# A change to a kernel

A Trainium2 kernel in Tile. Each change is traced through the code before it is run; then its result is given, and at the end why.

## The reference

~~~python
import numpy as np
import jax
import jax.numpy as jnp
def _softmax(x, axis=-1):
    return jax.nn.softmax(x, axis=axis)
def _gelu(x):
    return jax.nn.gelu(x, approximate=True)
def _silu(x):
    return jax.nn.silu(x)
def _sigmoid(x):
    return jax.nn.sigmoid(x)
def _layernorm(x, axis=-1, eps=1e-05):
    m = jnp.mean(x, axis=axis, keepdims=True)
    v = jnp.var(x, axis=axis, keepdims=True)
    return (x - m) / jnp.sqrt(v + eps)
def _scatter_add(tgt, idx, src, axis=0):
    return tgt.at[idx].add(src)
def _segment_sum(src, seg, n):
    return jax.ops.segment_sum(src, seg, n)
kernel_name = 'mk_prb_d1_jaxref_r4_f2f730'
def setup_inputs(seed: int=0):
    np.random.seed(seed)
    _w = jnp.asarray
    def _L0_attn_setup():
        import jax, jax.numpy as jnp
        import numpy as np
        D_MODEL = 256
        N_HEADS = 16
        HEAD_DIM = D_MODEL // N_HEADS
        ROPE_BASE = 10000.0
        def _rope(q, k):
            S, Dh = (q.shape[1], q.shape[-1])
            inv_freq = 1.0 / ROPE_BASE ** (jnp.arange(0, Dh, 2, dtype=jnp.float32) / Dh)
            t = jnp.arange(S, dtype=jnp.float32)
            freqs = jnp.outer(t, inv_freq)
            emb = jnp.concatenate([freqs, freqs], axis=-1)
            cos = jnp.cos(emb)[None, :, None, :]
            sin = jnp.sin(emb)[None, :, None, :]
            def rotate_half(v):
                v1, v2 = (v[..., :Dh // 2], v[..., Dh // 2:])
                return jnp.concatenate([-v2, v1], axis=-1)
            return (q * cos + rotate_half(q) * sin, k * cos + rotate_half(k) * sin)
        key = jax.random.key(seed)
        ks = jax.random.split(key, 5)
        B, S = (1, 1024)
        scale = 1.0 / np.sqrt(D_MODEL)
        x = jax.random.normal(ks[0], (B, S, D_MODEL), dtype=jnp.float32)
        Wq = jax.random.normal(ks[1], (D_MODEL, D_MODEL), dtype=jnp.float32) * scale
        Wk = jax.random.normal(ks[2], (D_MODEL, D_MODEL), dtype=jnp.float32) * scale
        Wv = jax.random.normal(ks[3], (D_MODEL, D_MODEL), dtype=jnp.float32) * scale
        Wo = jax.random.normal(ks[4], (D_MODEL, D_MODEL), dtype=jnp.float32) * scale
        return {'x': x, 'Wq': Wq, 'Wk': Wk, 'Wv': Wv, 'Wo': Wo}
    _L0_attn_in = _L0_attn_setup()
    def _L0_ffn_setup():
        import jax, jax.numpy as jnp
        import numpy as np
        TOPK = 4
        key = jax.random.key(seed)
        ks = jax.random.split(key, 9)
        B, T, D = (4, 512, 256)
        E, H = (32, 128)
        HS = H * TOPK
        s = lambda k, shape, fan: jax.random.normal(k, shape, dtype=jnp.float32) / np.sqrt(fan)
        return {'x': jax.random.normal(ks[0], (B, T, D), dtype=jnp.float32), 'router_w': s(ks[1], (E, D), D), 'router_bias': jnp.zeros((E,), dtype=jnp.float32), 'gate_w': s(ks[2], (E, H, D), D), 'up_w': s(ks[3], (E, H, D), D), 'down_w': s(ks[4], (E, D, H), H), 'sgate_w': s(ks[5], (HS, D), D), 'sup_w': s(ks[6], (HS, D), D), 'sdown_w': s(ks[7], (D, HS), HS)}
    _L0_ffn_in = _L0_ffn_setup()
    _d = {'L0_attn_x': _L0_attn_in['x'], 'L0_attn_Wq': _L0_attn_in['Wq'], 'L0_attn_Wk': _L0_attn_in['Wk'], 'L0_attn_Wv': _L0_attn_in['Wv'], 'L0_attn_Wo': _L0_attn_in['Wo'], 'L0_ffn_router_w': _L0_ffn_in['router_w'], 'L0_ffn_router_bias': _L0_ffn_in['router_bias'], 'L0_ffn_gate_w': _L0_ffn_in['gate_w'], 'L0_ffn_up_w': _L0_ffn_in['up_w'], 'L0_ffn_down_w': _L0_ffn_in['down_w'], 'L0_ffn_sgate_w': _L0_ffn_in['sgate_w'], 'L0_ffn_sup_w': _L0_ffn_in['sup_w'], 'L0_ffn_sdown_w': _L0_ffn_in['sdown_w']}
    _x0 = _d['L0_attn_x']
    _d['L0_attn_x'] = jax.random.normal(jax.random.fold_in(jax.random.key(seed), 1), (16, 512, 256), dtype=_x0.dtype)
    del _x0
    return _d
def reference(L0_attn_x, L0_attn_Wq, L0_attn_Wk, L0_attn_Wv, L0_attn_Wo, L0_ffn_router_w, L0_ffn_router_bias, L0_ffn_gate_w, L0_ffn_up_w, L0_ffn_down_w, L0_ffn_sgate_w, L0_ffn_sup_w, L0_ffn_sdown_w):
    def _L0_attn_ref(x, Wq, Wk, Wv, Wo):
        import jax, jax.numpy as jnp
        import numpy as np
        D_MODEL = 256
        N_HEADS = 16
        HEAD_DIM = D_MODEL // N_HEADS
        ROPE_BASE = 10000.0
        def _rope(q, k):
            S, Dh = (q.shape[1], q.shape[-1])
            inv_freq = 1.0 / ROPE_BASE ** (jnp.arange(0, Dh, 2, dtype=jnp.float32) / Dh)
            t = jnp.arange(S, dtype=jnp.float32)
            freqs = jnp.outer(t, inv_freq)
            emb = jnp.concatenate([freqs, freqs], axis=-1)
            cos = jnp.cos(emb)[None, :, None, :]
            sin = jnp.sin(emb)[None, :, None, :]
            def rotate_half(v):
                v1, v2 = (v[..., :Dh // 2], v[..., Dh // 2:])
                return jnp.concatenate([-v2, v1], axis=-1)
            return (q * cos + rotate_half(q) * sin, k * cos + rotate_half(k) * sin)
        B, S, _ = x.shape
        H, Dh = (N_HEADS, HEAD_DIM)
        q = (x @ Wq.T).reshape(B, S, H, Dh)
        k = (x @ Wk.T).reshape(B, S, H, Dh)
        v = (x @ Wv.T).reshape(B, S, H, Dh)
        q, k = _rope(q, k)
        scale = 1.0 / np.sqrt(Dh)
        scores = jnp.einsum('bqhd,bkhd->bhqk', q, k) * scale
        causal = jnp.triu(jnp.ones((S, S), dtype=bool), k=1)
        scores = jnp.where(causal, -jnp.inf, scores)
        attn = jax.nn.softmax(scores, axis=-1)
        out = jnp.einsum('bhqk,bkhd->bqhd', attn, v).reshape(B, S, H * Dh)
        return out @ Wo.T
    def _L0_ffn_ref(x, router_w, router_bias, gate_w, up_w, down_w, sgate_w, sup_w, sdown_w):
        import jax, jax.numpy as jnp
        import numpy as np
        TOPK = 4
        B, T, D = x.shape
        flat = x.reshape(B * T, D)
        logits = flat.astype(jnp.float32) @ router_w.T + router_bias
        scores = jax.nn.softmax(logits, axis=-1)
        topk_scores, topk_idx = jax.lax.top_k(scores, TOPK)
        topk_scores = topk_scores / jnp.clip(topk_scores.sum(axis=-1, keepdims=True), 1e-12, None)
        h = jax.nn.silu(jnp.einsum('nd,ehd->neh', flat, gate_w)) * jnp.einsum('nd,ehd->neh', flat, up_w)
        expert_out = jnp.einsum('neh,edh->ned', h, down_w)
        sel = jnp.take_along_axis(expert_out, topk_idx[:, :, None], axis=1)
        out = (sel * topk_scores.astype(flat.dtype)[:, :, None]).sum(axis=1)
        out = out + jax.nn.silu(flat @ sgate_w.T) * (flat @ sup_w.T) @ sdown_w.T
        return out.reshape(B, T, D)
    x = L0_attn_x
    xn = _layernorm(x, axis=-1)
    x = x + _L0_attn_ref(xn, L0_attn_Wq, L0_attn_Wk, L0_attn_Wv, L0_attn_Wo) + _L0_ffn_ref(xn, L0_ffn_router_w, L0_ffn_router_bias, L0_ffn_gate_w, L0_ffn_up_w, L0_ffn_down_w, L0_ffn_sgate_w, L0_ffn_sup_w, L0_ffn_sdown_w)
    return x
_drawn_inputs = setup_inputs
def setup_inputs(seed=0):
    import zlib
    import numpy as np
    out = dict(_drawn_inputs(seed))
    spreads = {'L0_ffn_router_bias': (0.0, 0.1)}
    factors = {}
    for name, (base, spread) in spreads.items():
        noise = np.random.default_rng([zlib.crc32(name.encode()), seed]).standard_normal(out[name].shape)
        drawn = base * np.exp(spread * noise) if base else spread * noise
        out[name] = jnp.asarray(drawn.astype(out[name].dtype))
    for name, factor in factors.items():
        out[name] = (out[name] * factor).astype(out[name].dtype)
    return out
~~~

## The kernel

This version passes the check below. Parts that the changes do not touch are left out, as marked.

~~~python
from contextlib import ExitStack
import numpy as np
import concourse.bass as bass
import concourse.tile as tile
from concourse import mybir
from concourse._compat import with_exitstack
from concourse.ap import dram_disjoint_views
from concourse.masks import make_identity
F32 = mybir.dt.float32
BF16 = mybir.dt.bfloat16
F16 = mybir.dt.float16
I32 = mybir.dt.int32
U32 = mybir.dt.uint32
AF = mybir.ActivationFunctionType
ALU = mybir.AluOpType
AX = mybir.AxisListType
PSUM = bass.MemoryType.PSUM
DRAM = bass.MemoryType.DRAM
P = 128
B, S, D = 16, 512, 256
NT = S // P
T = B * NT
NH, DH, HP = 16, 16, 32
NC = NH * HP // P
E, H, TOPK = 32, 128, 4
HS = H * TOPK
HB = 128
BLK, BC = 2 * HB, 2
NBLK = -(-((B * S * TOPK + E * (HB - 1)) // HB) // 2)
NJ = -(-NBLK // P)
KMAX = B * S // HB
XROWS = NBLK * BLK + E * HB
NVIEWS = 8
EPS = 1e-5
MASKED = -1e30
LOWEST = -3e38
ROPE_BASE = 10000.0
LAG = 10
ROUNDS = B * 2 * 10
BLOCKS_Q = [[(0, 3, 0)], [(0, 2, 0), (0, 0, 384)], [(0, 1, 0), (1, 1, 256)], [(1, 3, 0)], [(1, 2, 0), (1, 0, 384)]]
BLOCKS_K = [[(0, 0, 0)], [(0, 1, 0), (0, 3, 384)], [(0, 2, 0), (1, 2, 256)], [(1, 0, 0)], [(1, 1, 0), (1, 3, 384)]]
PLACE_K = {(c, k): (j, col) for j, blocks in enumerate(BLOCKS_K) for c, k, col in blocks}
R_ROUTED = 2 * B + 1
R_SCATTER = R_ROUTED + 3
R_MOE = 130
R_LAST = 302
N_FIRST, N_LATE = 6, 4
W_AT, E_AT, ID_AT, ROW = D, D + TOPK, D + 2 * TOPK, D + 2 * TOPK + 1
@with_exitstack
def block_kernel(ctx: ExitStack, tc, x, wqkv, wo, rope, rw, rb, wexp, sg, su, sd, out):
    nc = tc.nc
    ctx.enter_context(tc.manual_schedule())
    const = ctx.enter_context(tc.tile_pool(name="const", bufs=1))
    dram = ctx.enter_context(tc.tile_pool(name="dram", bufs=1, space=DRAM))
    xs = dram.tile([XROWS, ROW], F32, tag="xs", name="xs")
    moe = [dram.tile([B * S + P, D], F32, tag=f"moe{c}", name=f"moe{c}") for c in range(BC)]
    xt_d = dram.tile([B, P, 2, S], F32, tag="xt_d", name="xt_d")
    xn_d = dram.tile([B, P, NT, ROW], F32, tag="xn_d", name="xn_d")
    att_d = dram.tile([B, 2, P, 2, D], F32, tag="att_d", name="att_d")
    ps_q = ctx.enter_context(tc.tile_pool(name="ps_q", bufs=1, space=PSUM))
    ps_k = ctx.enter_context(tc.tile_pool(name="ps_k", bufs=1, space=PSUM))
    ps_o = ctx.enter_context(tc.tile_pool(name="ps_o", bufs=1, space=PSUM))
    psum = ctx.enter_context(tc.tile_pool(name="psum", bufs=3, space=PSUM))
    x_v = x.rearrange("b (i p) d -> b p i d", p=P)
    out_v = out.rearrange("b (i p) d -> b p i d", p=P)
    moe_v = [m[: B * S, :].rearrange("(b i p) d -> b p i d", b=B, p=P) for m in moe]
    ident = const.tile([P, P], F32, tag="ident", name="ident")
    make_identity(nc, ident)
    causal = const.tile([P, S], BF16, tag="causal", name="causal")
    nc.gpsimd.memset(causal, 0.0)
    nc.gpsimd.affine_select(
        out=causal[:, S - P :], in_=causal[:, S - P :], compare_op=ALU.is_ge, fill=MASKED, base=0,
        pattern=[[-1, P]], channel_multiplier=1,
    )
    junk = const.tile([P, S], BF16, tag="junk", name="junk")
    tri = const.tile([P, P], BF16, tag="tri", name="tri")
    ones = const.tile([P, P], BF16, tag="ones", name="ones")
    nc.gpsimd.memset(ones, 1.0)
    nc.gpsimd.affine_select(
        out=tri, in_=ones, compare_op=ALU.is_gt, fill=0.0, base=0,
        pattern=[[1, P]], channel_multiplier=-1,
    )
    rw_sb = const.tile([P, 2, E], F32, tag="rw", name="rw_sb")
    rb_sb = const.tile([P, E], F32, tag="rb", name="rb_sb")
    nc.scalar.dma_start(rw_sb, rw.rearrange("(c p) e -> p c e", p=P))
    nc.scalar.dma_start(rb_sb, rb.partition_broadcast(P))
    sg_sb = const.tile([P, 2, HS], F32, tag="sg", name="sg_sb")
    su_sb = const.tile([P, 2, HS], F32, tag="su", name="su_sb")
    sd_sb = const.tile([P, HS // P, D], F32, tag="sd", name="sd_sb")
# ... lines 90 to 92 left out
    wqkv_sb = const.tile([P, 2, 3 * D], F32, tag="wqkv", name="wqkv_sb")
    wo_sb = const.tile([P, 2, D], F32, tag="wo", name="wo_sb")
    rope_sb = const.tile([P, NT, 2, DH // 2], F32, tag="rope", name="rope_sb")
# ... lines 96 to 98 left out
    pos = const.tile([P, T, TOPK], I32, tag="pos", name="pos")
    gaps = const.tile([P, E], I32, tag="gaps", name="gaps")
    where = const.tile([P, NJ, BC], I32, tag="where", name="where")
    def bank(shape, name):
        return psum.tile(shape, F32, tag="m", name=name)
    fixed = ctx.enter_context(tc.tile_pool(name="afix", bufs=1))
    qk = [fixed.tile([P, 2 * NH, HP], F32, tag=f"qk{i}", name=f"qk{i}") for i in range(2)]
    va = [
        [fixed.tile([P, NH, HP], F32, tag=f"va{s}{i}", name=f"va{s}{i}") for i in range(NT)]
        for s in range(2)
    ]
    top = [
        [fixed.tile([P, P], F32, tag=f"top{c}{i}", name=f"top{c}{i}") for i in range(NT)]
# ... lines 112 to 114 left out
    def fetch(b):
        axts[b] = fixed.tile([P, 2, S], F32, tag="axt", name=f"axt_{b}", bufs=1)
        nc.sync.dma_start(axts[b], xt_d[b])
    def constant_heads(i):
        nc.vector.memset(qk[i], 0.0)
        nc.vector.memset(qk[i][:, NH:, DH : DH + 1], -1.0)
    def constant_values(s):
        for i in range(NT):
            nc.gpsimd.memset(va[s][i], 0.0)
            nc.gpsimd.memset(va[s][i][:, :, DH : DH + 1], 1.0)
    def constant_maxima():
        for c in range(2):
            for i in range(NT):
                nc.gpsimd.memset(top[c][i], 0.0)
    work = ctx.enter_context(tc.tile_pool(name="awork", bufs=2))
    stages = {}
    def open_pool(name):
        stages[name] = ctx.enter_context(ExitStack())
        return stages[name].enter_context(tc.tile_pool(name=name, bufs=2, side="right"))
    stores = []
    def half(v, b, i2):
        return v[b][:, 2 * i2 : 2 * i2 + 2, :]
    def issue_stores():
        for dst, tile in stores:
            nc.sync.dma_start(dst, tile)
        stores.clear()
    def load_sum(pool, user, b, i2, att=True):
        parts = []
        for k in range(BC + att):
            tag = f"{user}{k}"
            parts.append(
                pool.tile([P, 2, D], F32, tag=tag, name=f"{tag}_{b}_{i2}", bufs=2 if k else 3)
            )
            nc.sync.dma_start(parts[k], half(moe_v[k], b, i2) if k < BC else att_d[b, i2])
        return parts
    def shared_steps(pool, b, i2, late, sums):
        name = f"{b}_{i2}"
        hold = {}
        def load():
            hold["xt"] = pool.tile([P, 2, 2 * P], F32, tag="sxt", name=f"sxt_{name}", bufs=2)
            nc.sync.dma_start(hold["xt"], xt_d[b][:, :, 2 * i2 * P : 2 * (i2 + 1) * P])
        def gate_up(m):
            if m == 2 and late:
                hold["parts"] = load_sum(sums(), "late", b, i2)
            elif m == 2:
                hold["xr"] = pool.tile([P, 2, D], F32, tag="sxr", name=f"sxr_{name}", bufs=2)
                nc.sync.dma_start(hold["xr"], half(x_v, b, i2))
            if m == 0:
                hold["h"] = pool.tile([P, HS // P, 2 * P], F32, tag="hs", name=f"hs_{name}", bufs=2)
            ps = bank([P, 2, 2 * P], f"psgu_{name}_{m}")
            for u, w in ((0, sg_sb), (1, su_sb)):
                for c in range(2):
                    nc.tensor.matmul(
                        ps[:, u, :], lhsT=w[:, c, m * P : (m + 1) * P], rhs=hold["xt"][:, c, :],
                        start=(c == 0), stop=(c == 1),
                    )
            glu(pool, hold["h"][:, m, :], ps, f"s{name}_{m}")
        def down():
            hold["py"] = bank([P, 2, D], f"psd_{name}")
            down_half(0)
        def down_half(il):
            for m in range(HS // P):
                nc.tensor.matmul(
                    hold["py"][:, il, :], lhsT=hold["h"][:, m, il * P : (il + 1) * P],
                    rhs=sd_sb[:, m, :], start=(m == 0), stop=(m == HS // P - 1),
                )
            if il == 0 and late:
                hold["xr"], *parts = hold["parts"]
                for part in parts:
                    nc.vector.tensor_tensor(hold["xr"], hold["xr"], part, ALU.add)
            if il == 1:
                nc.vector.tensor_tensor(hold["xr"], hold["xr"], hold["py"], ALU.add)
                stores.append((half(out_v if late else moe_v[0], b, i2), hold["xr"]))
        return (
            load,
            [lambda m=m: gate_up(m) for m in range(HS // P)],
            [down, lambda: down_half(1)],
        )
    def glu(pool, dst, ps, name):
        th = pool.tile([P, 2 * P], F32, tag="th", name=f"th_{name}", bufs=2)
        nc.scalar.activation(th, ps[:, 0, :], AF.Tanh, scale=0.5)
        gs = pool.tile([P, 2 * P], F32, tag="gs", name=f"gs_{name}", bufs=2)
        nc.vector.scalar_tensor_tensor(gs, th, 1.0, ps[:, 0, :], ALU.add, ALU.mult)
        nc.vector.scalar_tensor_tensor(dst, gs, 0.5, ps[:, 1, :], ALU.mult, ALU.mult)
    def interleaved_shared(pool, halves, late=False, sums=None):
        made = [shared_steps(pool, b, i2, late, sums) for b, i2 in halves]
        out = []
        for n in range(len(made) + 1):
            dn = made[n - 1][2] if n else []
            gu = made[n][1] if n < len(made) else []
            if gu:
                def begin(n=n):
                    for m in (0, 1) if n == 0 else (n + 1,):
                        if m < len(made):
                            made[m][0]()
                    made[n][1][0]()
                out.append((1.7, begin))
                out.append((1.7, gu[1]))
            if dn:
                out.append((1.7, dn[0]))
            if gu:
                out.append((1.7, gu[2]))
            if dn:
                out.append((1.7, dn[1]))
            if gu:
                out.append((1.7, gu[3]))
        return out
    late_halves = [(b, 1) for b in range(B // 2 - N_LATE, B // 2)]
    early_halves = [(b, i2) for b in range(B) for i2 in range(2) if (b, i2) not in late_halves]
    epool = open_pool("early")
    lpool = open_pool("norm")
    ids = epool.tile([P, T + 1], I32, tag="ids", name="ids", bufs=1)
    nc.gpsimd.iota(ids, pattern=[[P, T + 1]], base=0, channel_multiplier=1)
    iota_e = epool.tile([P, E], F32, tag="iota_e", name="iota_e", bufs=1)
    nc.gpsimd.iota(
        iota_e, pattern=[[1, E]], base=0, channel_multiplier=0,
        allow_small_or_imprecise_dtypes=True,
    )
    power = epool.tile([P, NT], F32, tag="power", name="power", bufs=1)
    nc.gpsimd.memset(power, -0.5)
    cum = [epool.tile([P, E], BF16, tag=f"cum{k}", name=f"cum{k}", bufs=1) for k in range(2)]
    nc.gpsimd.memset(cum[0], 0.0)
    chosen_e = epool.tile([P, T, TOPK], F32, tag="chosen_e", name="chosen_e", bufs=1)
    ranks = epool.tile([P, T, E], F32, tag="ranks", name="ranks", bufs=1)
    xin, xns, xts, logits, chosen, before, wts = {}, {}, {}, {}, {}, {}, {}
    def one_hot(pool, b):
        hot = pool.tile([P, NT, TOPK, E], BF16, tag="hot", name=f"hot_{b}", bufs=1)
        nc.vector.tensor_tensor(
            hot,
            chosen_e[:, b * NT : (b + 1) * NT, :].unsqueeze(3).to_broadcast([P, NT, TOPK, E]),
            iota_e.unsqueeze(1).unsqueeze(1).to_broadcast([P, NT, TOPK, E]),
            ALU.is_equal,
        )
        return hot
    def load(b):
        xin[b] = lpool.tile([P, NT, D], F32, tag="xin", name=f"xin_{b}")
        nc.sync.dma_start(xin[b], x_v[b])
    def norm(b):
        bn = lpool.tile([P, NT, 6], F32, tag="bn", name=f"bn_{b}")
        mv = lpool.tile([P, NT, 2], F32, tag="mv", name=f"mv_{b}")
        for i in range(NT):
            nc.vector.bn_stats(bn[:, i, :], xin[b][:, i, :])
            nc.vector.bn_aggr(mv[:, i, :], bn[:, i, :])
        rs = lpool.tile([P, NT], F32, tag="rs", name=f"rs_{b}")
        nc.gpsimd.tensor_scalar_add(rs, mv[:, :, 1], EPS)
        nc.gpsimd.tensor_tensor(rs, rs, power, ALU.pow)
        xn = lpool.tile([P, NT, ROW], F32, tag="xn", name=f"xn_{b}", bufs=3)
        for i in range(NT):
            nc.gpsimd.tensor_scalar(
                xn[:, i, :D], xin[b][:, i, :], mv[:, i, 0:1], rs[:, i : i + 1],
                ALU.subtract, ALU.mult,
            )
        nc.gpsimd.tensor_copy(
            xn[:, :, ID_AT].bitcast(I32), ids[:, b * NT : (b + 1) * NT]
        )
        xns[b] = xn
        if (b, 1) in late_halves:
            nc.sync.dma_start(half(moe_v[0], b, 1), xin[b][:, 2:4, :])
    def turn(b, c):
        if c == 0:
            xts[b] = lpool.tile([P, 2, S], F32, tag="xt", name=f"xt_{b}")
        pt = bank([P, S], f"ptx_{b}_{c}")
        for i in range(NT):
            nc.tensor.transpose(
                pt[:, i * P : (i + 1) * P], xns[b][:, i, c * P : (c + 1) * P], ident
            )
        nc.scalar.copy(xts[b][:, c, :], pt)
        nc.scalar.dma_start(xt_d[b][:, c, :], xts[b][:, c, :])
    def route(b):
        pl = bank([P, P], f"pl_{b}")
        for c in range(2):
            for i in range(NT):
                nc.tensor.matmul(
                    pl[i * E : (i + 1) * E, :], lhsT=rw_sb[:, c, :],
                    rhs=xts[b][:, c, i * P : (i + 1) * P],
                    start=(c == 0), stop=(c == 1), skip_group_check=True,
                )
        lt = lpool.tile([P, P], F32, tag="lt", name=f"lt_{b}", bufs=2)
        nc.scalar.copy(lt, pl)
        logits[b] = lt
    def choose(b):
        ts = slice(b * NT, (b + 1) * NT)
        pl = bank([P, NT, E], f"plt_{b}")
        nc.tensor.transpose(pl.rearrange("p i e -> p (i e)"), logits.pop(b), ident)
        lg = lpool.tile([P, NT, E], F32, tag="lg", name=f"lg_{b}")
        nc.vector.tensor_tensor(
            lg, pl, rb_sb.unsqueeze(1).to_broadcast([P, NT, E]), ALU.add
        )
        idx8 = lpool.tile([P, NT, 8], U32, tag="idx8", name=f"idx8_{b}")
        top8 = lpool.tile([P, NT, 8], F32, tag="top8", name=f"top8_{b}")
        for i in range(NT):
            nc.vector.max(top8[:, i, :], lg[:, i, :])
            nc.vector.max_index(idx8[:, i, :], top8[:, i, :], lg[:, i, :])
        nc.vector.tensor_copy(chosen_e[:, ts, :], idx8[:, :, :TOPK])
        nc.gpsimd.tensor_copy(xns[b][:, :, E_AT : E_AT + TOPK], chosen_e[:, ts, :])
        hot = one_hot(lpool, b)
        wt = wts[b] = lpool.tile([P, NT, TOPK], F32, tag="wt", name=f"wt_{b}")
        nc.vector.tensor_tensor(
            wt, top8[:, :, :TOPK], top8[:, :, 0:1].to_broadcast([P, NT, TOPK]), ALU.subtract
        )
        nc.scalar.activation(wt, wt, AF.Exp)
        two = lpool.tile([P, NT, 2, E], BF16, tag="two", name=f"two_{b}")
        nc.gpsimd.tensor_tensor(two, hot[:, :, 0:2, :], hot[:, :, 2:4, :], ALU.add)
        ch = chosen[b] = lpool.tile([P, NT, E], BF16, tag="chosen", name=f"chosen_{b}")
        nc.gpsimd.tensor_tensor(ch, two[:, :, 0, :], two[:, :, 1, :], ALU.add)
        bf = before[b] = lpool.tile([P, NT, E], BF16, tag="before", name=f"before_{b}")
        nc.gpsimd.tensor_copy(bf[:, 0, :], cum[b % 2])
        for i in range(NT):
            nc.gpsimd.tensor_tensor(
                bf[:, i + 1, :] if i + 1 < NT else cum[(b + 1) % 2],
                bf[:, i, :], ch[:, i, :], ALU.add,
            )
    def rank(b):
# ... lines 328 to 333 left out
        ssum = lpool.tile([P, NT], F32, tag="ssum", name=f"ssum_{b}")
# ... lines 335 to 342 left out
    empty = epool.tile([P, ROW], F32, tag="empty", name="empty", bufs=1)
    nc.vector.memset(empty, 0.0)
    nc.gpsimd.tensor_copy(empty[:, ID_AT : ID_AT + 1].bitcast(I32), ids[:, T : T + 1])
    none = epool.tile([P, D], F32, tag="none", name="none", bufs=1)
# ... lines 347 to 350 left out
    def made(shape, name, dtype=F32):
        return epool.tile(shape, dtype, tag=name, name=name, bufs=1)
    total, nblk, tokens_end = made([P, E], "total"), made([P, E], "nblk"), made([P, E], "tokens_end")
    ends = [made([P, E], f"ends{k}") for k in range(2)]
    def count():
        pc = bank([P, E], "pc")
        nc.tensor.matmul(pc, lhsT=ones, rhs=cum[B % 2], start=True, stop=True)
        nc.vector.tensor_copy(total, pc)
    def half_blocks():
# ... lines 360 to 364 left out
        over = pools["rows"].tile([P, E, KMAX], BF16, tag="over", name="over", bufs=1)
# ... lines 366 to 374 left out
        step = 1
# ... lines 376 to 387 left out
    def place(b):
# ... lines 389 to 391 left out
        at = pool.tile([P, NT, E], F32, tag="at", name=f"at_{b}", bufs=1)
# ... lines 393 to 395 left out
        picked = pool.tile([P, NT, TOPK, E], F32, tag="picked", name=f"picked_{b}", bufs=1)
# ... lines 397 to 399 left out
        posf = pool.tile([P, NT, TOPK], F32, tag="posf", name=f"posf_{b}", bufs=2)
        nc.vector.tensor_reduce(posf, picked, AX.X, ALU.add)
        nc.vector.tensor_copy(pos[:, ts, :], posf)
    def reload(b):
        rows[b] = pools["rows"].tile([P, NT, ROW], F32, tag="rows", name=f"rows_{b}", bufs=3)
        nc.sync.dma_start(rows[b], xn_d[b])
        waiting.extend(
            (i * TOPK + j, pos[:, b * NT + i, j : j + 1], rows[b][:, i, :])
            for i in range(NT) for j in range(TOPK)
        )
    def scatter(most):
        for _ in range(min(most, len(waiting))):
            n, index, row = waiting.pop(0)
            nc.gpsimd.indirect_dma_start(
                out=views[n % NVIEWS],
                out_offset=bass.IndirectOffsetOnAxis(ap=index, axis=0),
                in_=row,
                in_offset=None,
            )
    def scatter_empty():
        waiting.extend((e, gaps[:, e : e + 1], empty) for e in range(E))
    def block_tables():
        iota_h, iota_r, iota_n = made([P, NJ * BC], "iota_h"), made([P, E], "iota_r"), made([P, 1], "iota_n")
# ... lines 423 to 432 left out
        def empty_rows():
            at, is_empty = made([P, E], "at"), made([P, E], "is_empty")
            nc.vector.tensor_scalar(at, ends[0], float(HB), iota_n, ALU.mult, ALU.add)
            nc.vector.tensor_tensor(is_empty, at, tokens_end, ALU.is_ge)
            nc.vector.tensor_tensor(at, at, iota_r, ALU.subtract)
            nc.vector.tensor_tensor(at, at, is_empty, ALU.mult)
            nc.vector.tensor_tensor(at, at, iota_r, ALU.add)
            nc.vector.tensor_copy(gaps, at)
        def experts():
            past = made([P, NJ * BC, E], "past")
            nc.vector.tensor_tensor(
                past,
                ends[0].unsqueeze(1).to_broadcast([P, NJ * BC, E]),
                iota_h.unsqueeze(2).to_broadcast([P, NJ * BC, E]),
                ALU.is_le,
            )
            exp_h = made([P, NJ * BC], "exp_h")
            nc.vector.tensor_reduce(exp_h, past, AX.X, ALU.add)
            nc.vector.tensor_scalar_min(exp_h, exp_h, float(E - 1))
            nc.vector.tensor_copy(where.rearrange("p j c -> p (j c)"), exp_h)
        return [empty_rows, experts]
    def on_sync(ap, most):
        _, values = nc.values_load_multi_w_load_instructions(
            ap, engines=[mybir.EngineType.SP], min_val=0, max_val=most,
            skip_runtime_bounds_check_because="a count cut to the last expert's number",
        )
        return values
    def clear_rows(n):
        nc.sync.dma_start(xs[n * HB : (n + 1) * HB, :], empty)
    def clear(n):
        m = moe[1] if n < T // 4 else moe[n - T // 4]
        n = min(n, T // 4)
        r = 4 if n < T // 4 else 1
        nc.sync.dma_start(
            m[n * 4 * P : (n * 4 + r) * P, :].rearrange("(p r) d -> p r d", p=P),
            none.unsqueeze(1).to_broadcast([P, r, D]),
        )
    def expert_steps(pool):
        w, xb, xt, ht, wrow, ybs, who = {}, {}, {}, {}, {}, {}, {}
        def fetch_rows(n):
            xb[n] = pool.tile([P, BC, ROW], F32, tag="xb", name=f"xb_{n}", bufs=5)
            nc.sync.dma_start(
                xb[n], xs[n * BLK : (n + 1) * BLK, :].rearrange("(c p) d -> p c d", p=P)
            )
        def fetch(n):
            w[n] = pool.tile([P, BC, 3 * D + 1], F32, tag="w", name=f"w_{n}", bufs=4)
            for c, e in enumerate(on_sync(where[n % P : n % P + 1, n // P, :], E - 1)):
                nc.sync.dma_start(w[n][:, c, :], wexp[bass.ds(e * P, P), :])
        def turned(n):
            pt = bank([P, 2, BLK], f"pxt_{n}")
            rows = xb[n]
            for c in range(BC):
                for dc in range(2):
                    nc.tensor.transpose(
                        pt[:, dc, c * P : (c + 1) * P], rows[:, c, dc * P : (dc + 1) * P], ident
                    )
            xt[n] = pool.tile([P, 2, BLK], F32, tag="xbt", name=f"xbt_{n}", bufs=2)
            nc.scalar.copy(xt[n], pt)
        def gate_up(n):
            pg = bank([P, 2, BLK], f"pg_{n}")
            rows = xt.pop(n)
            for u in range(2):
                for c in range(BC):
                    for dc in range(2):
                        at = (2 * u + dc) * H
                        nc.tensor.matmul(
                            pg[:, u, c * HB : (c + 1) * HB], lhsT=w[n][:, c, at : at + H],
                            rhs=rows[:, dc, c * HB : (c + 1) * HB],
                            start=(dc == 0), stop=(dc == 1),
                        )
            ht[n] = pool.tile([P, BLK], F32, tag="ht", name=f"ht_{n}", bufs=3)
            glu(pool, ht[n], pg, f"e{n}")
            four = pool.tile([P, BC, TOPK], F32, tag="four", name=f"four_{n}", bufs=2)
            for c in range(BC):
                nc.vector.scalar_tensor_tensor(
                    four[:, c, :], xb[n][:, c, E_AT : E_AT + TOPK], w[n][:, c, 3 * D :],
                    xb[n][:, c, W_AT : W_AT + TOPK], ALU.is_equal, ALU.mult,
                )
            wrow[n] = pool.tile([P, BC], F32, tag="wrow", name=f"wrow_{n}", bufs=3)
            nc.vector.tensor_reduce(wrow[n], four, AX.X, ALU.add)
            who[n] = pool.tile([P, BC], I32, tag="who", name=f"who_{n}", bufs=6)
            nc.vector.tensor_copy(who[n], xb.pop(n)[:, :, ID_AT].bitcast(I32))
        def down(n):
            py = bank([P, BC, D], f"py_{n}")
            h = ht.pop(n)
            for c in range(BC):
                nc.tensor.matmul(
                    py[:, c, :], lhsT=h[:, c * P : (c + 1) * P], rhs=w[n][:, c, 2 * D : 3 * D],
                    start=True, stop=True,
                )
            w.pop(n)
            yb = pool.tile([P, BC, D], F32, tag="yb", name=f"yb_{n}", bufs=3)
            weight = wrow.pop(n)
            for c in range(BC):
                nc.scalar.mul(yb[:, c, :], py[:, c, :], weight[:, c : c + 1])
            ybs[n] = yb
        def add_up(n):
            yb, at = ybs.pop(n), who.pop(n)
            for c in range(BC):
                nc.gpsimd.indirect_dma_start(
                    out=moe[c],
                    out_offset=bass.IndirectOffsetOnAxis(ap=at[:, c : c + 1], axis=0),
                    in_=yb[:, c, :], in_offset=None, compute_op=ALU.add,
                )
        def first(n):
# ... lines 538 to 557 left out
        return out
    def combine_steps(pool, halves):
        held = {}
        def load(b, i2):
            held[b, i2] = load_sum(pool, "sum", b, i2)
        def add(b, i2):
            xr, *parts = held.pop((b, i2))
            for part in parts:
                nc.vector.tensor_tensor(xr, xr, part, ALU.add)
            stores.append((half(out_v, b, i2), xr))
        def step(n):
            if n < len(halves):
                load(*halves[n])
            if n:
                add(*halves[n - 1])
        return [lambda n=n: step(n) for n in range(len(halves) + 1)]
    kts, qts, ots, oTs, pes, xrs = {}, {}, {}, {}, {}, {}
    def project(b, i):
        if i == 0:
            kts[b] = work.tile([P, NC, S], F32, tag="kt", name=f"kt_{b}")
            qts[b] = work.tile([P, NC, S], F32, tag="qt", name=f"qt_{b}")
        tok = slice(i * P, (i + 1) * P)
        pqk = bank([P, 2 * D], f"pqk_{b}_{i}")
        for c in range(2):
            nc.tensor.matmul(
                pqk, lhsT=axts[b][:, c, tok], rhs=wqkv_sb[:, c, : 2 * D],
                start=(c == 0), stop=(c == 1),
            )
        half = DH // 2
        pq3 = pqk.rearrange("p (a e) -> p a e", e=half)
        tcos = work.tile([P, 4 * NH, half], F32, tag="tcos", name=f"tcos_{b}_{i}", bufs=1)
        tsin = work.tile([P, 4 * NH, half], F32, tag="tsin", name=f"tsin_{b}_{i}", bufs=1)
        for dst, s in ((tcos, 0), (tsin, 1)):
            nc.vector.tensor_tensor(
                dst, pq3,
                rope_sb[:, i, s, :].unsqueeze(1).to_broadcast([P, 4 * NH, half]),
                ALU.mult,
            )
        c4 = tcos.rearrange("p (h s) e -> p h s e", s=2)
        s4 = tsin.rearrange("p (h s) e -> p h s e", s=2)
        nc.vector.tensor_tensor(
            qk[i % 2][:, :, :half], c4[:, :, 0, :], s4[:, :, 1, :], ALU.subtract
        )
        nc.vector.tensor_tensor(
            qk[i % 2][:, :, half:DH], c4[:, :, 1, :], s4[:, :, 0, :], ALU.add
        )
    def project_v(b, i):
        tok = slice(i * P, (i + 1) * P)
        pv = bank([P, D], f"pv_{b}_{i}")
        for c in range(2):
            nc.tensor.matmul(
                pv, lhsT=axts[b][:, c, tok], rhs=wqkv_sb[:, c, 2 * D :],
                start=(c == 0), stop=(c == 1),
            )
        nc.scalar.copy(va[b % 2][i][:, :, :DH], pv.rearrange("p (h e) -> p h e", e=DH))
    def turn_heads(b, i, dst, h0):
        tok = slice(i * P, (i + 1) * P)
        pt = bank([P, NC, P], f"pt_{b}_{i}_{h0}")
        for c in range(NC):
            nc.tensor.transpose(
                pt[:, c, :],
                qk[i % 2][:, h0 + 4 * c : h0 + 4 * c + 4, :].rearrange("p h e -> p (h e)"),
                ident,
            )
        nc.scalar.copy(dst[b][:, :, tok], pt)
    def scores(r):
        jobs = []
        if r < ROUNDS:
# ... lines 626 to 628 left out
            sq = ps_q.tile([P, 2, S], F32, tag="q", name=f"sq_{r}")
# ... lines 630 to 635 left out
        if r >= LAG:
# ... lines 637 to 639 left out
            st = ps_k.tile([P, 2, S], F32, tag="k", name=f"sk_{r}")
# ... lines 641 to 661 left out
        if r >= LAG:
            j = sk // 2
            pe = work.tile([P, 2, S], F32, tag="pe", name=f"pe_{r}", bufs=8)
            nc.scalar.activation(pe, st, AF.Exp, scale=DH ** -0.5)
            uncut.append((pe, j))
            pes[bk, pk, j, k0 // 2] = pe
    uncut = []
    def cut():
        for pe, j in uncut:
            for _, _, col in BLOCKS_K[j]:
                diag = pe[:, :, col : col + P]
                nc.gpsimd.affine_select(
                    out=diag, in_=diag, compare_op=ALU.is_ge, fill=0.0, base=0,
                    pattern=[[0, 2], [1, P]], channel_multiplier=-1,
                )
        uncut.clear()
    def maxima(b, p, c):
        pt = bank([P, S], f"pm_{b}_{p}_{c}")
        for i in range(NT):
            nc.tensor.transpose(pt[:, i * P : (i + 1) * P], top[c][i], ident)
        dst = qts[b][:, 2 * p + c, :]
        nc.vector.tensor_tensor(dst, dst, pt, ALU.add)
    pos_o = {}
    def values(b, p, c):
        po = ps_o.tile([P, S], F32, tag="o", name=f"po_{b}_{p}_{c}")
        for k in range(NT):
            j, col = PLACE_K[c, k]
            for g in range(4):
                nc.tensor.matmul(
                    po[g * HP : (g + 1) * HP, k * P :],
                    lhsT=va[b % 2][k][:, 8 * p + 4 * c + g, :],
                    rhs=pes[b, p, j, g // 2][:, g % 2, col : col + S - k * P],
                    start=(k == 0), stop=(k == NT - 1), skip_group_check=True,
                )
        oc = work.tile([P, S], F32, tag="oc", name=f"oc_{b}_{p}_{c}")
        nc.scalar.copy(oc, po)
        pos_o[b, p, c] = oc
    def normalized(b, p, c):
        oc = pos_o.pop((b, p, c))
        if c == 0:
            ots[b, p] = work.tile([P, NT, P], F32, tag="ot", name=f"ot_{b}_{p}")
        pt = bank([P, NT, P], f"pot_{b}_{p}_{c}")
        for i in range(NT):
            nc.tensor.transpose(pt[:, i, :], oc[:, i * P : (i + 1) * P], ident)
        p4 = pt.rearrange("p i (g e) -> p i g e", e=HP)
        rs = work.tile([P, NT, 4], F32, tag="rs", name=f"rs_{b}_{p}_{c}")
        nc.vector.reciprocal(rs, p4[:, :, :, DH])
        nc.vector.tensor_tensor(
            ots[b, p][:, :, 4 * c * DH : 4 * (c + 1) * DH].rearrange(
# ... lines 711 to 716 left out
    def turned(b, p):
        ot = ots.pop((b, p))
        pt = bank([P, S], f"pto_{b}_{p}")
        for i in range(NT):
            nc.tensor.transpose(pt[:, i * P : (i + 1) * P], ot[:, i, :], ident)
        oTs[b, p] = work.tile([P, S], F32, tag="oT", name=f"oT_{b}_{p}")
        nc.scalar.copy(oTs[b, p], pt)
    DIRECT = -(-(R_LAST + 3 - LAG - 21) // 20)
    def before_finish(b, i2):
        xrs[b, i2] = load_sum(pools["sums"], "last", b, i2, att=False)
    def finish(b, i2):
        pa = bank([P, 2, D], f"pa_{b}_{i2}")
        for il in range(2):
            i = 2 * i2 + il
# ... lines 731 to 735 left out
        if b < DIRECT:
            xr = work.tile([P, 2, D], F32, tag="xr", name=f"xr_{b}_{i2}", bufs=1)
            nc.scalar.copy(xr, pa)
            stores.append((att_d[b, i2], xr))
        else:
            xr, other = xrs.pop((b, i2))
            nc.vector.tensor_tensor(xr, xr, other, ALU.add)
            nc.vector.tensor_tensor(xr, xr, pa, ALU.add)
            stores.append((half(out_v, b, i2), xr))
    events = {}
    def at(r, cost, step):
        events.setdefault(r, []).append((cost, step))
    def to_heads(r, b, i):
        at(r, 1.75, lambda: project(b, i))
        at(r, 0.9, lambda: project_v(b, i))
        at(r + 1, 0.45, lambda: turn_heads(b, i, qts, 0))
        at(r + 1, 0.45, lambda: turn_heads(b, i, kts, NH))
    def routing_steps(it):
        one, two = [], []
        if 2 <= it < B + 2:
            two.append((0.1, lambda: rank(it - 2)))
        if it < B:
            one.append((0.0, lambda: norm(it)))
        if it + 1 < B:
            two.append((0.0, lambda: load(it + 1)))
        if 1 <= it < B + 1:
            one.append((0.45, lambda: turn(it - 1, 0)))
            one.append((0.45, lambda: turn(it - 1, 1)))
            one.append((0.9, lambda: route(it - 1)))
            two.append((0.1, lambda: choose(it - 1)))
        return one, two
    for it in range(2, B + 2):
        for k, steps in enumerate(routing_steps(it)):
            for cost, step in steps:
                at(2 * (it - 2) + k, cost, step)
    for b in range(B):
        for p in range(2):
# ... lines 773 to 779 left out
        for i2 in range(2):
# ... lines 781 to 791 left out
    def routed():
        stages.pop("norm").close()
        pools["rows"] = open_pool("rows")
    for r, step in (
        (R_ROUTED, routed), (R_ROUTED, count), (R_ROUTED + 1, half_blocks), (R_ROUTED + 2, first_rows)
    ):
        at(r, 0.0, step)
    empty_rows, experts = block_tables()
    at(R_SCATTER + 5, 0.0, empty_rows)
    at(R_SCATTER + 7, 0.0, experts)
    rows_in_all, rounds = B * NT * TOPK + E, R_MOE - 2 - R_SCATTER
    for b in range(B):
        r = max(0, b - 1) * NT * TOPK * rounds // rows_in_all
        at(R_SCATTER + r, 0.0, lambda b=b: place(b))
        at(R_SCATTER + max(0, b - 2) * NT * TOPK * rounds // rows_in_all, 0.0, lambda b=b: reload(b))
    at(R_MOE - 2 - rounds // 6, 0.0, scatter_empty)
    gone = 0
    for r in range(rounds):
        n = (r + 1) * rows_in_all // rounds - gone
        at(R_SCATTER + r, 0.0, lambda n=n: scatter(n))
        gone += n
    fill, combine = [], []
    def begin_shared():
        fill.extend(interleaved_shared(epool, early_halves[:N_FIRST]))
    def go_on_shared():
        fill.extend(interleaved_shared(epool, early_halves[N_FIRST:]))
    def begin_blocks():
        scatter(len(waiting))
        stages.pop("rows").close()
        stages.pop("early").close()
        pools["late"] = open_pool("late")
        fill.extend(expert_steps(open_pool("blocks")))
    def begin_sums():
        stages.pop("blocks").close()
        pools["sums"] = open_pool("sums")
        fill.extend(interleaved_shared(pools["late"], late_halves, True, lambda: pools["sums"]))
        combine.extend(combine_steps(
            pools["sums"],
            [(b, i2) for b in range(DIRECT) for i2 in range(2) if (b, i2) not in late_halves],
        ))
    load(0)
# ... lines 833 to 838 left out
    norm(1)
    load(2)
    constant_values(1)
    for c in range(2):
        turn(0, c)
    axts[0] = xts[0]
    for i in range(NT):
        project(0, i)
        project_v(0, i)
        if i == 0:
            route(0)
        turn_heads(0, i, qts, 0)
        turn_heads(0, i, kts, NH)
        if i == 1:
            choose(0)
    starts = {0: begin_shared, R_ROUTED + 1: go_on_shared, R_MOE: begin_blocks, R_LAST: begin_sums}
    last, full = ROUNDS + LAG + 16, ROUNDS + 6
    busy = [sum(c for c, _ in events.get(r, [])) + 1.3 * (r < ROUNDS + LAG) for r in range(last)]
    for r in range(last):
        if r in starts:
            for _, step in fill:
                step()
            fill.clear()
            issue_stores()
            starts[r]()
            until = min([n for n in starts if n > r], default=full)
            level = (sum(c for c, _ in fill) + sum(busy[r:until])) / (until - r)
            owed = 0.0
        cut()
        if r < ROUNDS + LAG:
            scores(r)
        issue_stores()
        owed = owed + level - busy[r] if r < full else 1e9
        todo = list(events.get(r, []))
        while fill and owed > fill[0][0] / 2:
            cost, step = fill.pop(0)
            step()
            owed -= cost
            if todo:
                todo.pop(0)[1]()
        for _, step in todo:
            step()
        if combine and r > R_LAST:
            combine.pop(0)()
    for step in combine:
        step()
    issue_stores()
    for stage in reversed(stages.values()):
        stage.close()
def kernel(**inputs):
# ... lines 889 to 891 left out
    def heads_first(name):
        return given[name].transpose(0, 2, 1).reshape(E, 2, P, H).transpose(0, 2, 1, 3).reshape(E, P, D)
# ... lines 894 to 917 left out
    args = [
        nc.dram_tensor(k, v.shape, mybir.dt.from_np(v.dtype), kind="ExternalInput").ap()
        for k, v in arrays.items()
    ]
    out = nc.dram_tensor("out", (B, S, D), F32, kind="ExternalOutput").ap()
# ... lines 923 to 926 left out
~~~

## The check

Each version is built for the chip and then run in the instruction-level simulator with its race detector on. The run must end, and the outputs must be finite and agree with the reference within bounds. A version can fail by a data race, a semaphore race, a deadlock, NaN or inf, wrong values, a read of memory that it has not written, or a refusal by the build. The simulator fills memory that was never written with NaN and refuses most reads of bytes that still belong to an earlier tile. Tile gives a tile its slot at its first write; tiles of one tag take their slots in the order in which the code first writes them, while other ready work may be reordered; a deadlock over slots is found when the kernel is built.

## Change 1, to the kernel above

~~~diff
--- before.py
+++ after.py
@@ -59,8 +59,7 @@
     att_d = dram.tile([B, 2, P, 2, D], F32, tag="att_d", name="att_d")
     ps_q = ctx.enter_context(tc.tile_pool(name="ps_q", bufs=1, space=PSUM))
     ps_k = ctx.enter_context(tc.tile_pool(name="ps_k", bufs=1, space=PSUM))
-    ps_o = ctx.enter_context(tc.tile_pool(name="ps_o", bufs=1, space=PSUM))
-    psum = ctx.enter_context(tc.tile_pool(name="psum", bufs=3, space=PSUM))
+    psum = ctx.enter_context(tc.tile_pool(name="psum", bufs=4, space=PSUM))
     x_v = x.rearrange("b (i p) d -> b p i d", p=P)
     out_v = out.rearrange("b (i p) d -> b p i d", p=P)
     moe_v = [m[: B * S, :].rearrange("(b i p) d -> b p i d", b=B, p=P) for m in moe]
@@ -147,10 +146,12 @@
             )
             nc.sync.dma_start(parts[k], half(moe_v[k], b, i2) if k < BC else att_d[b, i2])
         return parts
-    def shared_steps(pool, b, i2, late, sums):
+    def shared_steps(pool, b, i2, late, sums, xt=None):
         name = f"{b}_{i2}"
-        hold = {}
+        hold = {"xt": xt}
         def load():
+            if xt is not None:
+                return
             hold["xt"] = pool.tile([P, 2, 2 * P], F32, tag="sxt", name=f"sxt_{name}", bufs=2)
             nc.sync.dma_start(hold["xt"], xt_d[b][:, :, 2 * i2 * P : 2 * (i2 + 1) * P])
         def gate_up(m):
@@ -196,8 +197,11 @@
         gs = pool.tile([P, 2 * P], F32, tag="gs", name=f"gs_{name}", bufs=2)
         nc.vector.scalar_tensor_tensor(gs, th, 1.0, ps[:, 0, :], ALU.add, ALU.mult)
         nc.vector.scalar_tensor_tensor(dst, gs, 0.5, ps[:, 1, :], ALU.mult, ALU.mult)
-    def interleaved_shared(pool, halves, late=False, sums=None):
-        made = [shared_steps(pool, b, i2, late, sums) for b, i2 in halves]
+    def interleaved_shared(pool, halves, late=False, sums=None, xt=None):
+        made = [
+            shared_steps(pool, b, i2, late, sums, None if n else xt)
+            for n, (b, i2) in enumerate(halves)
+        ]
         out = []
         for n in range(len(made) + 1):
             dn = made[n - 1][2] if n else []
@@ -246,23 +250,41 @@
             ALU.is_equal,
         )
         return hot
+    unread = lpool.tile([P, D], BF16, tag="unread", name="unread", bufs=1)
     def load(b):
         xin[b] = lpool.tile([P, NT, D], F32, tag="xin", name=f"xin_{b}")
         nc.sync.dma_start(xin[b], x_v[b])
     def norm(b):
-        bn = lpool.tile([P, NT, 6], F32, tag="bn", name=f"bn_{b}")
-        mv = lpool.tile([P, NT, 2], F32, tag="mv", name=f"mv_{b}")
-        for i in range(NT):
-            nc.vector.bn_stats(bn[:, i, :], xin[b][:, i, :])
-            nc.vector.bn_aggr(mv[:, i, :], bn[:, i, :])
+        nm = lpool.tile([P, NT], F32, tag="nm", name=f"nm_{b}")
         rs = lpool.tile([P, NT], F32, tag="rs", name=f"rs_{b}")
-        nc.gpsimd.tensor_scalar_add(rs, mv[:, :, 1], EPS)
+        if b == 0:
+            bn = lpool.tile([P, NT, 6], F32, tag="bn", name=f"bn_{b}", bufs=1)
+            mv = lpool.tile([P, NT, 2], F32, tag="mv", name=f"mv_{b}", bufs=1)
+            for i in range(NT):
+                nc.vector.bn_stats(bn[:, i, :], xin[b][:, i, :])
+                nc.vector.bn_aggr(mv[:, i, :], bn[:, i, :])
+            nc.vector.tensor_scalar_mul(nm, mv[:, :, 0], -1.0)
+            nc.vector.tensor_scalar_add(rs, mv[:, :, 1], EPS)
+        else:
+            sums = lpool.tile([P, 2, NT], F32, tag="sums", name=f"sums_{b}")
+            for i in range(NT):
+                nc.scalar.activation(
+                    unread, xin[b][:, i, :], AF.Identity, accum_out=sums[:, 0, i : i + 1]
+                )
+            nc.vector.tensor_scalar_mul(nm, sums[:, 0, :], -1.0 / D)
+            for i in range(NT):
+                nc.scalar.activation(
+                    unread, xin[b][:, i, :], AF.Square, bias=nm[:, i : i + 1],
+                    accum_out=sums[:, 1, i : i + 1],
+                )
+            nc.gpsimd.tensor_scalar(rs, sums[:, 1, :], 1.0 / D, EPS, ALU.mult, ALU.add)
         nc.gpsimd.tensor_tensor(rs, rs, power, ALU.pow)
         xn = lpool.tile([P, NT, ROW], F32, tag="xn", name=f"xn_{b}", bufs=3)
+        engine = nc.gpsimd if b else nc.vector
         for i in range(NT):
-            nc.gpsimd.tensor_scalar(
-                xn[:, i, :D], xin[b][:, i, :], mv[:, i, 0:1], rs[:, i : i + 1],
-                ALU.subtract, ALU.mult,
+            engine.tensor_scalar(
+                xn[:, i, :D], xin[b][:, i, :], nm[:, i : i + 1], rs[:, i : i + 1],
+                ALU.add, ALU.mult,
             )
         nc.gpsimd.tensor_copy(
             xn[:, :, ID_AT].bitcast(I32), ids[:, b * NT : (b + 1) * NT]
@@ -500,7 +522,7 @@
                             rhs=rows[:, dc, c * HB : (c + 1) * HB],
                             start=(dc == 0), stop=(dc == 1),
                         )
-            ht[n] = pool.tile([P, BLK], F32, tag="ht", name=f"ht_{n}", bufs=3)
+            ht[n] = pool.tile([P, BLK], F32, tag="ht", name=f"ht_{n}", bufs=2)
             glu(pool, ht[n], pg, f"e{n}")
             four = pool.tile([P, BC, TOPK], F32, tag="four", name=f"four_{n}", bufs=2)
             for c in range(BC):
@@ -521,7 +543,7 @@
                     start=True, stop=True,
                 )
             w.pop(n)
-            yb = pool.tile([P, BC, D], F32, tag="yb", name=f"yb_{n}", bufs=3)
+            yb = pool.tile([P, BC, D], F32, tag="yb", name=f"yb_{n}", bufs=4)
             weight = wrow.pop(n)
             for c in range(BC):
                 nc.scalar.mul(yb[:, c, :], py[:, c, :], weight[:, c : c + 1])
@@ -683,7 +705,7 @@
         nc.vector.tensor_tensor(dst, dst, pt, ALU.add)
     pos_o = {}
     def values(b, p, c):
-        po = ps_o.tile([P, S], F32, tag="o", name=f"po_{b}_{p}_{c}")
+        po = bank([P, S], f"po_{b}_{p}_{c}")
         for k in range(NT):
             j, col = PLACE_K[c, k]
             for g in range(4):
@@ -748,8 +770,8 @@
     def to_heads(r, b, i):
         at(r, 1.75, lambda: project(b, i))
         at(r, 0.9, lambda: project_v(b, i))
-        at(r + 1, 0.45, lambda: turn_heads(b, i, qts, 0))
-        at(r + 1, 0.45, lambda: turn_heads(b, i, kts, NH))
+        at(r + 2, 0.45, lambda: turn_heads(b, i, qts, 0))
+        at(r + 2, 0.45, lambda: turn_heads(b, i, kts, NH))
     def routing_steps(it):
         one, two = [], []
         if 2 <= it < B + 2:
@@ -812,7 +834,9 @@
         gone += n
     fill, combine = [], []
     def begin_shared():
-        fill.extend(interleaved_shared(epool, early_halves[:N_FIRST]))
+        fill.extend(
+            interleaved_shared(epool, early_halves[:N_FIRST], xt=xts[0][:, :, : 2 * P])
+        )
     def go_on_shared():
         fill.extend(interleaved_shared(epool, early_halves[N_FIRST:]))
     def begin_blocks():
@@ -842,25 +866,31 @@
     for c in range(2):
         turn(0, c)
     axts[0] = xts[0]
+    begin_shared()
     for i in range(NT):
         project(0, i)
+        if i:
+            turn_heads(0, i - 1, qts, 0)
+            turn_heads(0, i - 1, kts, NH)
         project_v(0, i)
         if i == 0:
             route(0)
-        turn_heads(0, i, qts, 0)
-        turn_heads(0, i, kts, NH)
-        if i == 1:
+        fill.pop(0)[1]()
+        if i == 2:
             choose(0)
-    starts = {0: begin_shared, R_ROUTED + 1: go_on_shared, R_MOE: begin_blocks, R_LAST: begin_sums}
+    turn_heads(0, NT - 1, qts, 0)
+    turn_heads(0, NT - 1, kts, NH)
+    starts = {0: None, R_ROUTED + 1: go_on_shared, R_MOE: begin_blocks, R_LAST: begin_sums}
     last, full = ROUNDS + LAG + 16, ROUNDS + 6
     busy = [sum(c for c, _ in events.get(r, [])) + 1.3 * (r < ROUNDS + LAG) for r in range(last)]
     for r in range(last):
         if r in starts:
-            for _, step in fill:
-                step()
-            fill.clear()
-            issue_stores()
-            starts[r]()
+            if r:
+                for _, step in fill:
+                    step()
+                fill.clear()
+                issue_stores()
+                starts[r]()
             until = min([n for n in starts if n > r], default=full)
             level = (sum(c for c, _ in fill) + sum(busy[r:until])) / (until - r)
             owed = 0.0
~~~

### Trace

1. Hunks in order.
 - `ps_o` is removed and `psum` goes from 3 to 4 bufs (PSUM banks).
 - `shared_steps` and `interleaved_shared` gain `xt`. Only the first half of a list may get it, and its `load` then returns without a DMA.
 - `unread` [P, 256] BF16 is added in `lpool`. `norm` is rewritten with new tags `nm` and `sums`; `bn` and `mv` get bufs=1; for b > 0 the sums run on ScalarE.
 - `ht` goes from 3 to 2 bufs and `yb` from 3 to 4.
 - `values` takes its output from `bank(...)`.
 - `turn_heads` moves from r+1 to r+2.
 - `begin_shared` passes `xts[0][:, :, : 2 * P]`.
 - The prologue calls `begin_shared()`, pops four fill steps, delays each turn by one chunk and moves `choose(0)` to i == 2. Round 0 no longer flushes or starts anything.

2. PSUM space. `sq` is [P, 2, 512] F32 = 4096 bytes = 2 banks, and `st` is the same. Four `m` slots of 2048 bytes give 2+2+4 = 8 banks. The old sum was 2+2+1+3 = 8. It fits exactly.

3. `values` in a shared bank. `po` is [P, 512] F32, one whole bank. The matmuls write `po[g * HP : (g + 1) * HP, k * P :]`, with start only at k=0, which covers columns 0..511 of quadrant g. Does a start in one quadrant clear another? The Trainium skill's PSUM page gives the cleared region as bank × written quadrants, so each g clears its own. k=1..3 add onto set bits. All 128 partitions and all columns are written before `nc.scalar.copy(oc, po)`. Stale bits from an earlier `m` tile are cleared at k=0. Closed.

4. Can a held bank deadlock the pool? The one bank held across steps is `hold["py"]`, from `down` to `down_half(1)`. In the fill list these are separated by gu[2], and events may fall between them. With py held, three slots serve the others, where two served before. `values` joins those users, and its reader is the next statement. No second py opens, because `down` of half n+1 comes after `down_half(1)` of half n in the list. No cycle.

5. `values` waits on `pes`, written by `nc.scalar.activation(pe, ...)` and then cut on GpSimd. These are issued earlier; a later bank user behind `po` only waits. The ScalarE copy of `po` follows those exps in queue order, so it blocks nothing that `po` needs. Closed.

6. `norm(0)`. `nm = -mean` and `rs = var + EPS` on VectorE, then `pow` with `power` -0.5 on GpSimd. `xn` = (x + nm) · rs, the same as (x − mean) · rs. The operands are SBUF F32 with [P,1] scalars of one dtype. Legal.

7. `norm(b)`, b ≥ 1. For i=0..3, Identity with `accum_out=sums[:, 0, i:i+1]` gives the row sum over 256, and `nm` = sum · (−1/256). Square with bias nm gives Σ(x−m)² into `sums[:, 1, i]`, and GpSimd computes · 1/D + EPS. That is the biased variance, as `jnp.var` gives. Is the accumulation in low precision? Only the discarded elementwise result is BF16. The activation-table page says the accumulator output adds the fp32 results, and `sums` is F32. `unread` is written by one engine only and never read as data. All four columns of `sums[:, 0]` are written before `nm`, and all four of `sums[:, 1]` before `rs`.

8. Does `norm` make a cross-engine cycle? ScalarE Identity → VectorE nm → ScalarE Square → GpSimd rs → GpSimd xn. Each edge points to a later instruction in the code. The `nm`, `rs` and `sums` slots of b are freed by readers of b−2, issued earlier. `xin[b]` is loaded in the preceding iteration: `load(2)` stands before the loop, and `load(it + 1)` sits in the second round of iteration it. The DMA and both passes depend on one tile. No cycle.

9. Space in `norm`. `unread` is 512 bytes and the new statistics total close to the old. `blocks` loses 1024 (`ht`, 256·4) and gains 2048 (`yb`, 2·256·4), a net 1 KiB. Other tiles of `early`, open beside `norm`, are in left-out lines, so no total can be formed there.

10. `ht` with 2 slots. `gate_up(n)` writes it and `down(n)` reads it. Their interleaving is in left-out lines of `expert_steps`, so the lag cannot be checked. With down one step behind, two tiles are live and two slots suffice. `yb` only gains a slot.

11. First half with `xt`. `early_halves[0]` is (0, 0), since the late halves are (4..7, 1). Columns 0..255 of `xts[0]` are tokens 0..255, which is what the DMA of `xt_d[0][:, :, 0:256]` fetched. Both c are written by `turn(0, c)` before `begin_shared()`. The fill list starts with begin, gu[1], gu[2], gu[3] of half 0, because dn is empty at n=0. Four pops in the i loop take exactly these. All readers of that view are therefore issued before round 0.

12. Is `xts[0]` overwritten early? Tag `xt` has two slots. `turn(1, 0)` takes the second and `turn(2, 0)` reuses the first after its readers: the stores to `xt_d[0]`, project, project_v, route and the four gate_ups, all already issued. Closed.

13. `sxt` rotation. begin of n=0 calls `made[0][0]()` (returns) and `made[1][0]()` (loads half 1). begin n=1 loads half 2, and begin n=2 loads half 3 into half 1's slot after that half's gu[3]. Safe. The half 1 load reads `xt_d[0]`, a DRAM tile written by the issued scalar DMAs, an access that Tile orders.

14. Are `sg_sb` and `su_sb` loaded by then? Every line between the left-out 833-838 and the old round 0 is printed and none loads them, so their loads come from earlier code, before the new call. The same holds for the inputs of `gate_up(2)`, whose `xr` comes from input `x`.

15. Prologue turns. i=0: project writes qk[0]. i=1: project writes qk[1], then qk[0] is turned. i=2: project writes qk[0], already turned, then qk[1] is turned. i=3: qk[1] is rewritten after its turn, and qk[0] is turned. After the loop qk[1] is turned. All four chunks of `qts[0]` and `kts[0]` precede `scores(0)`. `choose(0)` at i=2 finds `logits[0]` from `route(0)` at i=0, and comes before `choose(1)`, so `cum` keeps its order.

16. `turn_heads` at r+2. Can project(b, i+2) overwrite qk[i % 2] first? The rounds of `to_heads` are in left-out lines. If chunks are at least one round apart in order, project of i+2 falls at r+2 or later. At r+2 the turn was appended earlier by the `to_heads` of chunk i and runs first. The remaining question is the last turn against the first `scores` of that batch, whose placement is not printed. Nothing printed shows a miss.

17. Round 0. `if r:` skips the flush and the None. `level` is still computed from the remaining fill, and `owed` is set. At R_ROUTED + 1 and later the start functions run as before, and leftover fill is flushed first.

18. Weighing. No certain fault appears. The unchecked spots are the `to_heads` deadline, the `ht` lag and 1 KiB in `blocks`. The riskiest new access is gate_up reading `xts[0]`, closed by the four `fill.pop(0)[1]()` calls before the loop and by Tile holding the slot for `turn(2, 0)`. The forecast is a pass.

Verdict before the run: it passes the check (chance of passing: 83 in 100).

### Result

The version produced NaN or inf.

~~~text
NonfiniteError: xt_d_65 has 65536 nan elements, 100%
~~~

## Trying a fix

The message names DRAM tile `xt_d`: all 65536 elements, 128·2·256, the size of one `sxt` load. Step 13 skips what begin of n=1 loads: half 2, (1, 0), from `xt_d[1]`. The four pops of `fill.pop(0)[1]()` put that begin at the head of the list in round 0. There `step()` runs before `todo.pop(0)[1]()`, while `turn(1, 0)` and `turn(1, 1)`, which write `xt_d[1]`, are events of round 0 (it=2, k=0). The read comes first in the code, so Tile cannot make it wait for a later write, and it finds NaN. That round 0's `owed` exceeds 0.85 is likely; left-out costs enter it. A repair can put round 0's events before this begin. Holding fill until round 1 keeps the early first half and the prefetch.

~~~diff
--- before.py
+++ after.py
@@ -901,5 +901,5 @@
         owed = owed + level - busy[r] if r < full else 1e9
         todo = list(events.get(r, []))
-        while fill and owed > fill[0][0] / 2:
+        while r and fill and owed > fill[0][0] / 2:
             cost, step = fill.pop(0)
             step()
~~~

Round 0 now runs all its events through the last loop, so both writes of `xt_d[1]` precede the load in round 1. Half 3 reads the same batch. Half 4 needs `turn(2, c)` of round 2 and is loaded by the thirteenth step of the remaining list, which round 1 and the start of round 2 can hardly reach. The order of events is unchanged. What stays open is the unprinted placement of the delayed head turns, the `ht` lag and the space in `blocks`. Chance of passing: 85 in 100.

The patched version passed the check.

The run confirms that running round 0's events ahead of `begin` for n=1 cures the fault; the patched version was not run on a chip. The guard gives up every fill step of round 0, though only that load had to wait; moving the load to a later step would also serve if both turns still came first. That half 4 is loaded after `turn(2, c)` still hangs on the costs, some of them left out; the pass bears it out here. Step 13 does not skip half 2: it says "begin n=1 loads half 2". What it leaves out is the batch.

## Why change 1 failed

A load traced ahead of its writer has no earlier write to depend on: Tile orders accesses as the code issues them, so here it could only make the write wait for the read.

In the kernel before the change, `begin` for n=1 was the fifth fill step. The four before it each popped a waiting event or ran in a later round, so `norm(2)` and both turns were out.

The result on a chip would be wrong too (not run): `gate_up` multiplies whatever DRAM held, and the product reaches `out`.

The trace in hindsight. Step 13 went wrong: it checked the `sxt` slots, and the DRAM writer of half 1 only. It never named half 2 as (1, 0), the first half that needs `xt_d[1]`. "Tile orders" holds only for a write already traced.

Step 17 noted that fill remained at round 0 but did not ask which entry came first. Step 11 had already shown which four steps the pops take. The next entry, set against `routing_steps(2)` and the loop's `step()` before `todo.pop(0)[1]()`, would have shown the inversion.

Whether round 0 takes a fill step rests partly on left-out costs. The printed ones alone fall short: 32 steps of 1.7 remain over 34 rounds, 1.6 a round, and round 0's printed events cost 1.8 against an average of about 0.9, so `owed` comes to about 0.7, below 0.85, before the left-out events are counted. The runs settle it: the patched version differs only in taking no fill step in round 0, and it passed. Step 18 then named the read of `xts[0]`, a sound access, as the riskiest.

To carry over. When a change runs some steps of an interleaved list ahead of time, recompute where each remaining step now falls, and check that everything it reads has its writer called earlier in the code, batch by batch.
